# Layer 1 scatter passes resized, sum schedule and final-phase loading retuned, and the hand-over from overlapped to final sums simplified

A Trainium2 kernel in raw Bass, reviewed for correctness before it was run.

## The reference

~~~python
import numpy as np
import jax
import jax.numpy as jnp
def _softmax(x, axis=-1):
    return jax.nn.softmax(x, axis=axis)
def _gelu(x):
    return jax.nn.gelu(x, approximate=True)
def _silu(x):
    return jax.nn.silu(x)
def _sigmoid(x):
    return jax.nn.sigmoid(x)
def _layernorm(x, axis=-1, eps=1e-05):
    m = jnp.mean(x, axis=axis, keepdims=True)
    v = jnp.var(x, axis=axis, keepdims=True)
    return (x - m) / jnp.sqrt(v + eps)
def _scatter_add(tgt, idx, src, axis=0):
    return tgt.at[idx].add(src)
def _segment_sum(src, seg, n):
    return jax.ops.segment_sum(src, seg, n)
kernel_name = 'mk_gnn_preln_d2_gnn_r8_ed991d'
def setup_inputs(seed: int=0):
    np.random.seed(seed)
    _w = jnp.asarray
    def _rec_inputs():
        import jax
        import jax.numpy as jnp
        _gk = jax.random.key(seed)
        x = -0.000202 + 1 * jax.random.normal(jax.random.fold_in(_gk, 1), (12500, 128), jnp.float32)
        _s = jax.random.randint(jax.random.fold_in(_gk, 2), (100000,), 0, 12500, jnp.int32)
        _d = jax.random.randint(jax.random.fold_in(_gk, 3), (100000,), 0, 12500, jnp.int32)
        _loop = jnp.arange(12500, dtype=jnp.int32)
        src = jnp.concatenate([_s, _d, _loop])
        dst = jnp.concatenate([_d, _s, _loop])
        _o = jnp.argsort(dst, stable=True)
        src = src[_o]
        dst = dst[_o]
        edge_type_9 = jax.random.randint(jax.random.fold_in(_gk, 12), (212500,), 0, 9, jnp.int32)
        return (x, src, dst, edge_type_9)
    x, src, dst, edge_type_9 = _rec_inputs()
    def _L0_gnn_setup():
        import jax, jax.numpy as jnp
        import numpy as np
        NUM_EDGE_TYPES = 8
        HIDDEN = 128
        N_NODES = 6250
        N_EDGES = 75000
        def _gru_cell(x, h, W_ih, W_hh, b_ih, b_hh):
            H = h.shape[-1]
            gi = x @ W_ih.T + b_ih
            gh = h @ W_hh.T + b_hh
            i_r, i_z, i_n = (gi[:, :H], gi[:, H:2 * H], gi[:, 2 * H:])
            h_r, h_z, h_n = (gh[:, :H], gh[:, H:2 * H], gh[:, 2 * H:])
            r = jax.nn.sigmoid(i_r + h_r)
            z = jax.nn.sigmoid(i_z + h_z)
            n = jnp.tanh(i_n + r * h_n)
            return (1.0 - z) * n + z * h
        key = jax.random.key(seed)
        ks = jax.random.split(key, 10)
        H = HIDDEN
        h = jax.random.normal(ks[0], (N_NODES, H), dtype=jnp.float32)
        edge_index = jax.random.randint(ks[1], (2, N_EDGES), 0, N_NODES, dtype=jnp.int32)
        edge_type = jax.random.randint(ks[2], (N_EDGES,), 0, NUM_EDGE_TYPES + 1, dtype=jnp.int32)
        s = 1.0 / np.sqrt(H)
        W_msg = jax.random.uniform(ks[3], (H, H), jnp.float32, -s, s)
        b_msg = jax.random.uniform(ks[4], (H,), jnp.float32, -s, s)
        edge_embed = jax.random.normal(ks[5], (NUM_EDGE_TYPES + 1, H), dtype=jnp.float32)
        W_ih = jax.random.uniform(ks[6], (3 * H, H), jnp.float32, -s, s)
        W_hh = jax.random.uniform(ks[7], (3 * H, H), jnp.float32, -s, s)
        b_ih = jax.random.uniform(ks[8], (3 * H,), jnp.float32, -s, s)
        b_hh = jax.random.uniform(ks[9], (3 * H,), jnp.float32, -s, s)
        return {'h': h, 'edge_index': edge_index, 'edge_type': edge_type, 'num_nodes': N_NODES, 'W_msg': W_msg, 'b_msg': b_msg, 'edge_embed': edge_embed, 'W_ih': W_ih, 'W_hh': W_hh, 'b_ih': b_ih, 'b_hh': b_hh}
    _L0_gnn_all = _L0_gnn_setup()
    _L0_gnn_in = {k: v for k, v in _L0_gnn_all.items() if k in ('W_msg', 'b_msg', 'edge_embed', 'W_ih', 'W_hh', 'b_ih', 'b_hh')}
    del _L0_gnn_all
    def _L1_gnn_setup():
        import jax, jax.numpy as jnp
        import numpy as np
        N = 12500
        E = 200000
        F_IN = 128
        F_OUT = 128
        BN_EPS = 1e-05
        key = jax.random.key(seed)
        ks = jax.random.split(key, 8)
        x = jax.random.normal(ks[0], (N, F_IN), dtype=jnp.float32)
        edge_index = jax.random.randint(ks[1], (2, E), 0, N, dtype=jnp.int64)
        eps = jnp.zeros((), dtype=jnp.float32)
        lim1 = 1.0 / np.sqrt(F_IN)
        W1 = jax.random.uniform(ks[2], (F_OUT, F_IN), minval=-lim1, maxval=lim1, dtype=jnp.float32)
        b1 = jax.random.uniform(ks[3], (F_OUT,), minval=-lim1, maxval=lim1, dtype=jnp.float32)
        gamma = jnp.ones((F_OUT,), dtype=jnp.float32)
        beta = jnp.zeros((F_OUT,), dtype=jnp.float32)
        lim2 = 1.0 / np.sqrt(F_OUT)
        W2 = jax.random.uniform(ks[4], (F_OUT, F_OUT), minval=-lim2, maxval=lim2, dtype=jnp.float32)
        b2 = jax.random.uniform(ks[5], (F_OUT,), minval=-lim2, maxval=lim2, dtype=jnp.float32)
        return {'x': x, 'edge_index': edge_index, 'eps': eps, 'W1': W1, 'b1': b1, 'gamma': gamma, 'beta': beta, 'W2': W2, 'b2': b2}
    _L1_gnn_all = _L1_gnn_setup()
    _L1_gnn_in = {k: v for k, v in _L1_gnn_all.items() if k in ('eps', 'W1', 'b1', 'gamma', 'beta', 'W2', 'b2')}
    del _L1_gnn_all
    return {'x': x, 'src': src, 'dst': dst, 'edge_type_9': edge_type_9, 'L0_gnn_W_msg': _L0_gnn_in['W_msg'], 'L0_gnn_b_msg': _L0_gnn_in['b_msg'], 'L0_gnn_edge_embed': _L0_gnn_in['edge_embed'], 'L0_gnn_W_ih': _L0_gnn_in['W_ih'], 'L0_gnn_W_hh': _L0_gnn_in['W_hh'], 'L0_gnn_b_ih': _L0_gnn_in['b_ih'], 'L0_gnn_b_hh': _L0_gnn_in['b_hh'], 'L1_gnn_eps': _L1_gnn_in['eps'], 'L1_gnn_W1': _L1_gnn_in['W1'], 'L1_gnn_b1': _L1_gnn_in['b1'], 'L1_gnn_gamma': _L1_gnn_in['gamma'], 'L1_gnn_beta': _L1_gnn_in['beta'], 'L1_gnn_W2': _L1_gnn_in['W2'], 'L1_gnn_b2': _L1_gnn_in['b2']}
def reference(x, src, dst, edge_type_9, L0_gnn_W_msg, L0_gnn_b_msg, L0_gnn_edge_embed, L0_gnn_W_ih, L0_gnn_W_hh, L0_gnn_b_ih, L0_gnn_b_hh, L1_gnn_eps, L1_gnn_W1, L1_gnn_b1, L1_gnn_gamma, L1_gnn_beta, L1_gnn_W2, L1_gnn_b2):
    import jax
    import jax.numpy as jnp
    def _L0_gnn_ref(h, edge_index, edge_type, num_nodes, W_msg, b_msg, edge_embed, W_ih, W_hh, b_ih, b_hh):
        import jax, jax.numpy as jnp
        import numpy as np
        NUM_EDGE_TYPES = 8
        HIDDEN = 128
        N_NODES = 6250
        N_EDGES = 75000
        def _gru_cell(x, h, W_ih, W_hh, b_ih, b_hh):
            H = h.shape[-1]
            gi = x @ W_ih.T + b_ih
            gh = h @ W_hh.T + b_hh
            i_r, i_z, i_n = (gi[:, :H], gi[:, H:2 * H], gi[:, 2 * H:])
            h_r, h_z, h_n = (gh[:, :H], gh[:, H:2 * H], gh[:, 2 * H:])
            r = jax.nn.sigmoid(i_r + h_r)
            z = jax.nn.sigmoid(i_z + h_z)
            n = jnp.tanh(i_n + r * h_n)
            return (1.0 - z) * n + z * h
        src = edge_index[0]
        dst = edge_index[1]
        src_h = h[src] @ W_msg.T + b_msg
        emb = edge_embed[jnp.clip(edge_type, 0, NUM_EDGE_TYPES)]
        msg = src_h + emb
        messages = jax.ops.segment_sum(msg, dst, num_segments=num_nodes)
        h_new = _gru_cell(messages, h[:num_nodes], W_ih, W_hh, b_ih, b_hh)
        result = jnp.zeros_like(h).at[:num_nodes].set(h_new)
        return result
    def _L1_gnn_ref(x, edge_index, eps, W1, b1, gamma, beta, W2, b2):
        import jax, jax.numpy as jnp
        import numpy as np
        N = 12500
        E = 200000
        F_IN = 128
        F_OUT = 128
        BN_EPS = 1e-05
        row, col = (edge_index[0], edge_index[1])
        agg = jax.ops.segment_sum(x[col], row, num_segments=x.shape[0])
        h = (1.0 + eps) * x + agg
        h = h @ W1.T + b1
        mu = jnp.mean(h, axis=0)
        var = jnp.mean(jnp.square(h - mu), axis=0)
        h = (h - mu) * jax.lax.rsqrt(var + BN_EPS) * gamma + beta
        h = jax.nn.relu(h)
        return h @ W2.T + b2
    edge_index = jnp.stack([src, dst])
    h = jnp.maximum(_layernorm(x, axis=-1), 0.0)
    x = x + _L0_gnn_ref(h, edge_index, edge_type_9, 12500, L0_gnn_W_msg, L0_gnn_b_msg, L0_gnn_edge_embed, L0_gnn_W_ih, L0_gnn_W_hh, L0_gnn_b_ih, L0_gnn_b_hh)
    h = jnp.maximum(_layernorm(x, axis=-1), 0.0)
    x = x + _L1_gnn_ref(h, edge_index, L1_gnn_eps, L1_gnn_W1, L1_gnn_b1, L1_gnn_gamma, L1_gnn_beta, L1_gnn_W2, L1_gnn_b2)
    return x
_drawn_inputs = setup_inputs
def setup_inputs(seed=0):
    import zlib
    import numpy as np
    out = dict(_drawn_inputs(seed))
    spreads = {'L1_gnn_gamma': (1.0, 0.2), 'L1_gnn_beta': (0.0, 0.285)}
    factors = {'L0_gnn_b_ih': 6.479, 'L0_gnn_b_hh': 7.439, 'L1_gnn_b1': 8.0}
    for name, (base, spread) in spreads.items():
        noise = np.random.default_rng([zlib.crc32(name.encode()), seed]).standard_normal(out[name].shape)
        drawn = base * np.exp(spread * noise) if base else spread * noise
        out[name] = jnp.asarray(drawn.astype(out[name].dtype))
    for name, factor in factors.items():
        out[name] = (out[name] * factor).astype(out[name].dtype)
    return out
~~~

## The kernel before

This version passed the check below.

Parts that the change does not touch are left out, as marked.

~~~python
from contextlib import ExitStack
import concourse.bass as bass
from concourse import mybir
N, F, E, TYPES = 12500, 128, 212500, 9
P = 128
BLOCKS = -(-N // P)
NPAD = BLOCKS * P
COLS = 1664
EPAD = COLS * P
TILES = EPAD // P
TPP = TILES // P
STEPS = E // P + BLOCKS
CH = 16
PAIRS = -(-STEPS // (2 * CH))
CHUNKS = 2 * PAIRS
STEPS_P = CHUNKS * CH
G = 4
GPC = CH // G
GROUPS = STEPS_P // G
TGROUPS = TILES // G
TCHUNKS = TILES // CH
TB = TILES // P
RGROUPS = 2 * GPC
BATCH = 8 * CH
BGROUPS = BATCH // G
BATCHES = TILES // BATCH
LEAD = 3
GATHERED = TGROUPS // RGROUPS * G * 16
RSLOTS = 4
BODIES = CHUNKS // RSLOTS
V_PIECES = 3
OH_V, OH_P = 7, 5
SB = -(-STEPS_P // P)
SW = SB * P
RW = 136
PIECES, HALVES = 3, 2
TROWS = HALVES * PIECES * TYPES
KEY = F
FAR = 255.0
NBK = BLOCKS + 1
PADNODE = BLOCKS * P
LNG = 7
LNW = LNG * P
LN_TURNS = BLOCKS // LNG
NBUF = 4
NHI, NLO = 13, 8
DCOLS = 8
DPIECE = P
DPIECES = COLS // DPIECE
DROWS, DW = DCOLS * NHI, DCOLS * NLO
DIG_AT = 3
NG = 2
GW = NG * P
TURNS = BLOCKS // NG
ACT_BLOCKS = 46
VG = 4
VGROUPS = (BLOCKS - ACT_BLOCKS) // VG
FIN = 7
WIDE = 4 * P
WTURNS = -(-NPAD // WIDE)
WSLOTS = 4
FINW = NPAD // FIN
PASSES = (896, 384, 256, 128)
SUM_RATE = (6, 4, 8)
NPASS = len(PASSES)
PADS = EPAD - E
USED = [n + BLOCKS for n in PASSES[:-1]] + [(PASSES[-1] * P - PADS) // P + BLOCKS]
SCHUNKS = [-(-(n + BLOCKS) // CH) for n in PASSES]
FIRST_C = [sum(SCHUNKS[:z]) for z in range(NPASS)]
TILES_BY = [sum(PASSES[:z + 1]) for z in range(NPASS)]
OV = FIRST_C[-1]
FCH = SCHUNKS[-1]
FBODIES = FCH // RSLOTS
XB = 10
XLAST = (BLOCKS - (FBODIES - 1) * RSLOTS * XB) // (FCH - FBODIES * RSLOTS)
XPIECES = 16 * -(-BLOCKS // XB)
XPARTS = (FBODIES - 1) * RSLOTS + FCH - FBODIES * RSLOTS
ALLC = OV + FCH
SUMS = ALLC * CH
SS = -(-SUMS // P)
ROWS_D = SUMS * P
def pick_phases():
    turns = TURNS // 2
    plan, at = [(0, 1, None, 0, 0), (1, turns, None, 0, 0), (turns, turns + 1, None, 0, 0)], turns + 1
    for z in range(NPASS - 1):
        a = -(-(-(-(TILES_BY[z] + BLOCKS) // CH)) // 2)
        assert at <= a
        plan.append((at, a, None, 0, 0))
        s, n, rate = FIRST_C[z], SCHUNKS[z], SUM_RATE[z]
        plan.append((a, a + 1, s, rate, rate))
        full = n // rate
        plan.append((a + 1, a + full, s + rate, rate, rate))
        at = a + full
        if n % rate:
            plan.append((at, at + 1, s + full * rate, n % rate, rate))
            at += 1
    assert at <= PAIRS
    plan.append((at, PAIRS, None, 0, 0))
    return [p for p in plan if p[1] > p[0]]
PICK_PHASES = pick_phases()
D_OWN = NPASS * DW
D_BLK = D_OWN + NPASS * NLO
D_COL = D_BLK + NPASS * DROWS
T_BLOCK, T_SLOT, T_NEED, T_PICK, T_END = 0, SB, 32, 32 + SB, 64
TABR = T_END + G
LN_EPS = 1e-5
BN_EPS = 1e-5
CF = {}
for _name, _width in (("ident", P), ("ones", P), ("before", P), ("iota", P), ("iota_p", 1), ("thr", NBK), ("node", NBK),
                      ("blk", NBK), ("step", SS), ("done", SS), ("lneps", 1), ("bneps", 1), ("pad", RW),
                      ("diag", DCOLS * NLO), ("own_hi", NHI), ("piece", 3)):
    CF[_name] = (sum(w for _, w in CF.values()), _width)
CF_W = sum(w for _, w in CF.values())
def build_gnn(nc, x, edges, dst_next, weights, bias_cols, embed, b_msg, b2, eps1, consts, out):
    f32, i32, bf16 = mybir.dt.float32, mybir.dt.int32, mybir.dt.bfloat16
    ALU, ACT, AX = mybir.AluOpType, mybir.ActivationFunctionType, mybir.AxisListType
    ds = bass.ds
    ctx = ExitStack()
    with ctx:
        ctx.enter_context(nc.allow_non_contiguous_dma(reason="small step tables"))
        ctx.enter_context(nc.allow_low_precision(reason="sums of indices into int32: exact below 2**24"))
        def sb(name, shape, dt=f32):
            return ctx.enter_context(nc.sbuf_tensor("sb_" + name, shape, dt))
        held = {}
        def S(name):
            if name not in held:
                held[name] = ctx.enter_context(nc.semaphore(name))
            return held[name]
        def wait(engine, name, value):
            if not isinstance(value, int) or value > 0:
                engine.wait_ge(S(name), value)
        def plain(engine):
            engine.sem_inc(S("passed"), 1)
        table_d = nc.dram_tensor("msg_table", (NPAD + 1, F), f32).ap()
        packed_d = nc.dram_tensor("packed_edges", (TILES, P), i32).ap()
        tables_d = nc.dram_tensor("step_tables", (TABR, P), i32).ap()
        needs_d = nc.dram_tensor("step_tile_groups", (SB, P // G), i32).ap()
        sumrow_d = nc.dram_tensor("sum_block_offsets", (SS * P,), i32).ap()
        loc_d = nc.dram_tensor("step_targets", (SW, P), bf16).ap()
        rows_d = nc.dram_tensor("rows_by_src", (ROWS_D, RW), f32).ap()
        x1_d = nc.dram_tensor("x_after_layer0", (NPAD, F), f32).ap()
        H = sb("H", [P, NPAD])
        Y = sb("Y", [P, NPAD + (G - 1) * P])
# ... lines 144 to 150 left out
        posE = sb("posE", [P, TILES], i32)
        rowtab = sb("rowtab", [97, max(STEPS_P, SUMS)], i32)
        steprow, slotrow, sumrow = rowtab[0:1, 0:STEPS_P], rowtab[32:33, 0:STEPS_P], rowtab[96:97, 0:SUMS]
        needrow, endrow = rowtab[64:65, 0:GROUPS], rowtab[64:65, GROUPS:GROUPS + TGROUPS]
# ... lines 155 to 176 left out
        ps = ctx.enter_context(nc.psum_tensor("ps", [P, 8, 512], f32))
# ... lines 178 to 181 left out
        def yv(k, dt):
            return Y[:, k * COLS:(k + 1) * COLS].bitcast(dt) if dt is not f32 else Y[:, k * COLS:(k + 1) * COLS]
        raw_dst, raw_src, raw_typ, packed, nxt = (yv(k, i32) for k in range(5))
        dblk, hi_b = yv(5, bf16)[:, 0:COLS], yv(5, bf16)[:, COLS:2 * COLS]
# ... lines 186 to 213 left out
        fin_stats = stepE[:, 0:WTURNS * 6]
        at = [0]
        def small(n, dt=f32):
            v = smalls[:, at[0]:at[0] + n]
            at[0] += n
            return v if dt is f32 else v.bitcast(dt)
        part_d = small(NBK)
        start_d = small(NBK)
# ... lines 222 to 253 left out
        TW = PIECES * TYPES
# ... lines 255 to 282 left out
        def sum_loop(engine, body):
            with engine.Fori(0, FBODIES) as j:
                for r in range(RSLOTS):
                    body(j * RSLOTS, j, r)
            for r in range(FCH - FBODIES * RSLOTS):
                body(FBODIES * RSLOTS, FBODIES, r)
        def wide_loop(engine, body):
            for k in range(WSLOTS):
# ... lines 291 to 295 left out
        def rows_used(r):
            return 16 * len(range(r, OV, 2)) if r < 2 else 0
        def rows_turn(s, k):
            return (s - k) * 8 + 16
        def pick_loop(engine, body, unrolled=0):
            for a, b, s0, n, rate in PICK_PHASES:
                def pair(j):
                    for k in range(2):
                        half = rate // 2
                        sums = [((j - a) * rate + s0 + i, (s0 + i) % 2) for i in range(half * k, min(half * k + half, n))] if n else []
                        own = b <= TURNS // 2 or (b == TURNS // 2 + 1 and k < TURNS % 2)
                        body(j, k, sums, s0 if j is a and k == 0 and s0 in FIRST_C else None, own)
                if b - a == 1 or b <= unrolled:
                    for j in range(a, b):
                        pair(j)
                else:
                    with engine.Fori(a, b) as j:
                        pair(j)
        @block.sync
        def _(sp):
# ... lines 316 to 372 left out
            for z in range(NPASS):
                for c in range(USED[z] // CH, SCHUNKS[z]):
                    q = max(0, USED[z] - c * CH)
                    sp.dma_start(rows_d.rearrange("(c p k) w -> c p k w", p=P, k=CH)[FIRST_C[z] + c][:, q:CH, :],
                                 const("pad").unsqueeze(1).to_broadcast([P, CH - q, RW])).then_inc(S("pads_out"), 16)
                    fixed += 16
# ... lines 379 to 387 left out
            def relay(j, r):
                m = j * RGROUPS + r
                sp.wait_ge(S(f"ring_dma{r}"), j * (G * 16) + G * 16)
                nc.sync.sem_inc(S("tiles_in"), 1)
                if not isinstance(m, int) or m >= LEAD:
                    last = sp.value_load(endrow[:, ds(m - LEAD, 1)], min_val=1, max_val=GROUPS)
                    sp.wait_ge(S("agg_done"), last)
# ... lines 395 to 397 left out
            for r in range(RGROUPS):
                relay(0, r)
                if r == 0:
                    pad_tile(0, 0)
                    sp.wait_ge(S("pads_out"), fixed + 16)
                    pad_tile(1, 0)
                else:
                    pad_tiles(r)
            with sp.Fori(1, padded // RGROUPS) as j:
# ... lines 407 to 420 left out
            def x1_out(i):
                x1v = x1_d.rearrange("(b p) f -> p b f", p=P)
                sp.wait_ge(S("x1_kept"), i + 1)
                sp.dma_start(x1v[:, ds(i * NG, NG), :], H[:, ds(i * GW, GW)].rearrange("p (b f) -> p b f", f=F)) \
                    .then_inc(S("x1_out"), 16)
            cell_in(0, 0)
# ... lines 427 to 449 left out
                    sp.wait_ge(S(f"ring_dma{r}"), GATHERED + TILES_BY[z] // (RGROUPS * G) * G * 16)
            def srows_in(s, k):
                sp.dma_start(srows[k].rearrange("p a w -> p (a w)"), rows_v[ds(s, 1), :, :].rearrange("a p w -> (a p) w")) \
                    .then_inc(S(f"rows_in{k}"), 16)
            sp.wait_ge(S("x1_kept"), TURNS)
            sp.wait_ge(S("loc_out"), 16)
            loc_in(0, 0)
            loc_in(1, 1)
            def feed(j, k, sums, first, own):
                c = j * 2 + k
                if first in FIRST_C:
                    z = FIRST_C.index(first)
                    landed(z)
                    for s, h in ((first, first % 2), (first + 1, 1 - first % 2)):
                        wait(sp, "sum_done", (s - 1) * GPC)
                        srows_in(s, h)
                if not (isinstance(c, int) and c + 2 >= CHUNKS):
                    sp.wait_ge(S("pick_oh"), (c + 1) * GPC)
                    loc_in(c + 2, k)
                for s, h in sums:
                    after = [FIRST_C[z + 1] for z in range(NPASS - 1) if isinstance(s, int) and s < FIRST_C[z + 1]]
                    if not (isinstance(s, int) and s + 2 >= after[0]):
                        sp.wait_ge(S("sum_done"), (s + 1) * GPC)
                        srows_in(s + 2, h)
            pick_loop(sp, feed)
            sp.wait_ge(S("picked"), GROUPS)
            landed(NPASS - 1)
            def rows_in(c, r):
                sp.dma_start(rrows[r].rearrange("p a w -> p (a w)"), rows_v[ds(c + OV, 1), :, :].rearrange("a p w -> (a p) w")) \
                    .then_inc(S(f"rows_in{r}"), 16)
            x1v = x1_d.rearrange("(b p) f -> p b f", p=P)
            ov = out.rearrange("(b p) f -> p b f", p=P)
            def fin_in(i, n=RSLOTS * XB):
                for a in range(0, n, XB):
                    w = min(XB, n - a)
                    sp.dma_start(H[:, ds(i * (RSLOTS * XB * F) + a * F, w * F)].rearrange("p (b f) -> p b f", f=F),
                                 x1v[:, ds(i * (RSLOTS * XB) + a, w), :]).then_inc(S("fin_x"), 16)
            sp.wait_ge(S("sum_done"), OV * GPC)
            for r in range(RSLOTS):
                rows_in(r, r)
            fin_in(0)
            def next_rows(j):
                for r in range(RSLOTS):
                    sp.wait_ge(S("sum_done"), ((j - 1) * RSLOTS + r + 3) * GPC + OV * GPC)
                    rows_in(j * RSLOTS + r, r)
            with sp.Fori(1, FBODIES - 1) as j:
                next_rows(j)
                fin_in(j)
            next_rows(FBODIES - 1)
            fin_in(FBODIES - 1, BLOCKS - (FBODIES - 1) * RSLOTS * XB)
            for r in range(FCH - FBODIES * RSLOTS):
                sp.wait_ge(S("sum_done"), ((FBODIES - 1) * RSLOTS + r + 3) * GPC + OV * GPC)
                rows_in(FBODIES * RSLOTS + r, r)
            for i in range(FIN):
                sp.wait_ge(S("out_ready"), -(-((i + 1) * FINW) // WIDE))
                sp.dma_start(ov[:, i * (BLOCKS // FIN):(i + 1) * (BLOCKS // FIN), :],
                             H[:, i * FINW:(i + 1) * FINW].rearrange("p (b f) -> p b f", f=F)).then_inc(S("out_done"), 16)
            sp.wait_ge(S("out_done"), FIN * 16)
        @block.gpsimd
        def _(pool):
            pool.wait_ge(S("flag_set"), 1)
            unsorted = pool.value_load(flag[0:1, 0:1], min_val=0, max_val=1)
            with pool.If(unsorted == 0):
                pool.wait_ge(S("packed_out"), 16)
            with pool.If(unsorted != 0):
                with pool.Fori(0, COLS // G) as n:
                    pool.wait_ge(S("sort_pos"), n + 1)
                    plain(pool)
                    for q in range(G):
                        pool.indirect_dma_start(
# ... lines 520 to 541 left out
            def gather(b, h):
                pool.wait_ge(S("idx_ready"), b + 1)
                for g in range(BGROUPS):
# ... lines 545 to 548 left out
                    for q in range(G):
                        pool.indirect_dma_start(out=ring[:, r * G + q, 0:F], out_offset=None, in_=table_d[:, :],
                                                in_offset=bass.IndirectOffsetOnAxis(
                                                    ap=idxslot[:, h, g * G + q:g * G + q + 1], axis=0)) \
                            .then_inc(S(f"ring_dma{r}"), 16)
                    if g == BGROUPS // 2 and not (isinstance(b, int) and b == BATCHES - 1):
                        place_idx(b + 1, 1 - h, srcI)
            pool.wait_ge(S("tab_pad"), 16)
# ... lines 557 to 566 left out
            def scatter(b, h):
                pool.wait_ge(S("idx_ready"), BATCHES + b + 1)
                for g in range(BGROUPS):
# ... lines 570 to 572 left out
                    for q in range(G):
                        pool.indirect_dma_start(
                            out=rows_d[:, :], out_offset=bass.IndirectOffsetOnAxis(
                                ap=idxslot[:, h, g * G + q:g * G + q + 1], axis=0),
                            in_=ring[:, r * G + q, :], in_offset=None).then_inc(S(f"ring_dma{r}"), 16)
                    if g == BGROUPS // 2 and not (isinstance(b, int) and b == BATCHES - 1):
                        place_idx(b + 1, 1 - h, posE)
            pool.wait_ge(S("pads_out"), 16 * sum(SCHUNKS[z] - USED[z] // CH for z in range(NPASS)) + NPASS * BLOCKS * 32)
            pool.wait_ge(S("posE_ready"), 1)
            place_idx(0, 0, posE)
            batch_loop(scatter)
            def key_onehots(c0, j, r):
                k = r % 2
                pool.wait_ge(S(f"rows_in{r}"), j * 16 + 16 + rows_used(r))
                pool.wait_ge(S("sum_done"), (c0 + r + 1 + OV) * GPC)
                plain(pool)
                for q in range(OH_V, OH_V + OH_P):
# ... lines 590 to 593 left out
        def _(act):
# ... lines 595 to 633 left out
            for f, (dst_t, total) in enumerate(((srcI, TILES), (locE, SW), (typE, SW))):
                for a in range(4):
                    w = min(512, total - a * 512)
                    act.wait_ge(S("fields_T"), f * 4 + a + 1)
                    nc.scalar.copy(dst_t[:, a * 512:a * 512 + w], bank((f % 2) * 4 + a)[:, 0:w]).then_inc(S("fields_moved"), 1)
# ... lines 639 to 663 left out
            for g in range(GPC):
                move_counts(g, g % 2)
                if g >= 2:
                    clear_banks(g, g)
                else:
                    act.wait_ge(S("counts_moved"), g + 1)
                    zero_counts(g).then_inc(S("counts_zero"), 1)
# ... lines 671 to 733 left out
            def key_onehots(c0, j, r):
                k = r % 2
                act.wait_ge(S(f"rows_in{r}"), j * 16 + 16 + rows_used(r))
                act.wait_ge(S("sum_done"), (c0 + r + 1 + OV) * GPC)
                for q in range(OH_V + OH_P, CH):
                    o = nc.scalar.activation(oh[:, k, q, :], iota_f, ACT.Abs, bias=rrows[r][:, q, KEY:KEY + 1], scale=-1.0)
# ... lines 740 to 743 left out
                for g in range(GPC):
                    act.wait_ge(S("bank_free"), (c0 + r + OV) * GPC + g + 1)
                    nc.scalar.copy(bank(r % 2 * GPC + g), zeros_b[:, :]).then_inc(S("bank_zero"), 1)
            sum_loop(act, key_onehots)
            def lin1(i, k, w):
                w = w if w == WIDE else N - (WTURNS - 1) * WIDE
                act.wait_ge(S("lin1_ps"), i + 1)
                nc.scalar.activation(Y[:, ds(i * WIDE, w)], bank(4 + k)[:, 0:w], ACT.Identity, bias=bcol[:, 6:7]) \
# ... lines 752 to 762 left out
        def _(dve):
# ... lines 764 to 866 left out
            link(vs.tensor_tensor(tile_f, const("step")[:, 0:SB], bstep_d, ALU.subtract))
            link(vs.tensor_scalar(tile_i, tile_f, float(TILES - 1), None, ALU.min))
            vs.tensor_scalar(slot_i, tile_i, 2 * CH - 1, None, ALU.bitwise_and)
            vs.tensor_scalar(pslot_i, tile_i, CH - 1, None, ALU.bitwise_and)
# ... lines 871 to 880 left out
            vs.tensor_copy(tables_f[:, T_BLOCK:T_BLOCK + SB], boff_f)
            vs.tensor_scalar(tables_f[:, T_END:T_END + G], end_i, float(GROUPS), None, ALU.min)
            vs.tensor_scalar(tables_f[:, T_SLOT:T_SLOT + SB], slot_i, float(RW), None, ALU.mult)
            vs.tensor_scalar(tables_f[:, T_PICK:T_PICK + SB], pslot_i, float(P), None, ALU.mult)
# ... lines 885 to 922 left out
            LOC, SRC, VAL = fld[4], fld[3], fld[5]
# ... lines 924 to 957 left out
            for z in range(NPASS):
                m = vs.tensor_scalar(base_s[:, z, :], firsts3[:, z, :], float(FIRST_C[z] * CH), float(P), ALU.add, ALU.mult)
            m.then_inc(S("base_s"), 1)
            link(vs.tensor_scalar(fldi[3], fldi[0], 15, None, ALU.bitwise_and))
            vs.tensor_copy(VAL, fldi[3]).then_inc(S("field"), 1)
            lastv = lastrow
            for z in range(NPASS):
                last = firsts3[64:65, z, 1:NBK]
                vs.tensor_scalar(lastv[:, 0, z * BLOCKS:(z + 1) * BLOCKS], last, float(FIRST_C[z] * CH - 1), None, ALU.add)
                link(vs.tensor_scalar(lastv[:, 1, z * BLOCKS:(z + 1) * BLOCKS], last, float(FIRST_C[z] * CH - 2), 0.0,
                                      ALU.add, ALU.max))
            dve.wait_ge(S("starts_ps_s"), 1)
            low = digits[64:65, 0:2 * NPASS * BLOCKS].bitcast(i32).rearrange("p (a b) -> p a b", a=2)
# ... lines 971 to 1000 left out
            def layer0(j, k, ranks=True):
                c = j * 2 + k
                offs = group_offsets(c)
                for g in range(GPC):
                    n = c * GPC + g
                    if ranks:
# ... lines 1007 to 1013 left out
                        block_sums(n + 1, (g + 1) % G)
                    if g == 2 and not (isinstance(c, int) and c == CHUNKS - 1):
                        step_onehots(c + 1, 1 - k)
                    if isinstance(n, int) and n == 0:
                        dve.wait_ge(S("y_zero"), 1)
                    dve.wait_ge(S("agg_done"), n + 1)
# ... lines 1020 to 1069 left out
            def cell_turn(i, k, j=None):
                first, last = (i, i) if isinstance(i, int) else (4, TURNS - 1)
                o = 1 - k
                gate, blend, add = last < TURNS, first >= 1 and last - 1 < TURNS, first >= 2 and last - 2 < TURNS
                var, keep = first >= 3 and last - 3 < TURNS, first >= 4
                if keep:
                    dve.wait_ge(S("bn3"), i - 3)
# ... lines 1077 to 1103 left out
                if var:
                    dve.wait_ge(S("bn2"), i - 2)
                    dve.wait_ge(S("x1_stats"), i - 3) if keep else None
                    plain(dve)
                    for b in range(NG):
# ... lines 1109 to 1128 left out
            def norm_relu(i):
                v = H[:, (ACT_BLOCKS + i * VG) * P:(ACT_BLOCKS + (i + 1) * VG) * P]
                dve.wait_ge(S("h2_scaled"), i + 1)
                vs.tensor_scalar(v, v, 0.0, None, ALU.max).then_inc(S("h2_vec"), 1)
            dve.wait_ge(S("x1_stored"), 1)
            dve.wait_ge(S("rstdn_ready"), 1)
# ... lines 1135 to 1149 left out
            def sum_keys(s, k, g):
                if g == 0:
                    dve.wait_ge(S(f"rows_in{k}"), rows_turn(s, k))
                wait(dve, "sum_done", (s - 1) * GPC + g + 1)
                vs.tensor_tensor(skeys[g].rearrange("p (q e) -> p q e", e=P),
                                 srows[k][:, g * G:(g + 1) * G, KEY:KEY + 1].to_broadcast([P, G, P]),
                                 iota_f.unsqueeze(1).to_broadcast([P, G, P]), ALU.is_equal).then_inc(S("key_oh_v"), 1)
            def sum_add(s, g, offs):
                n = s * GPC + g
                dve.wait_ge(S("sum_done"), n + 1)
                wait(dve, "bank_free", n)
                yb = Y[:, ds(offs[g], 512)]
                vs.tensor_tensor(yb, yb, bank(GPC + g), ALU.add).then_inc(S("bank_free"), 1)
            def picks_and_sums(j, k, sums, first, own):
                layer1_pick(j, k)
                if own:
                    own_rows(j * 2 + k, k)
                offs = []
                for i, (s, h) in enumerate(sums):
                    offs.append(group_offsets(s, sumrow, (regs, regs_o)[i % 2]))
                    for g in range(GPC):
                        sum_keys(s, h, g)
                        if i:
                            sum_add(sums[i - 1][0], g, offs[i - 1])
                for g in range(GPC if sums else 0):
                    sum_add(sums[-1][0], g, offs[-1])
            dve.wait_ge(S("steprow_in"), 96)
            pick_loop(dve, picks_and_sums)
            def key_onehots(c0, j, r, piece):
                k = r % 2
                dve.wait_ge(S(f"rows_in{r}"), j * 16 + 16 + rows_used(r))
                dve.wait_ge(S("sum_done"), (c0 + r + 1 + OV) * GPC)
                a, b = (piece * 2 + 1 if piece else 0), piece * 2 + 3
                vs.tensor_tensor(oh[:, k, a:b, :], rrows[r][:, a:b, KEY:KEY + 1].to_broadcast([P, b - a, P]),
                                 iota_f.unsqueeze(1).to_broadcast([P, b - a, P]), ALU.is_equal).then_inc(S("key_oh_v"), 1)
            b2_blocks = b2b[:, :].unsqueeze(1)
            def add_b2(i, r):
                if r == 0:
                    dve.wait_ge(S("fin_x"), XPIECES if isinstance(i, int) and i == FBODIES - 1 else i * 64 + 64)
                w = XLAST if isinstance(i, int) and i == FBODIES - 1 else XB
                v = H[:, ds(i * (RSLOTS * XB * F) + r * w * F, w * F)].rearrange("p (b f) -> p b f", f=F)
                vs.tensor_tensor(v, v, b2_blocks.to_broadcast([P, w, F]), ALU.add).then_inc(S("b2_added"), 1)
            def layer1_sum(c0, j, r):
                offs = group_offsets(c0 + r + OV, sumrow)
                for g in range(GPC):
                    n = (c0 + r + OV) * GPC + g
                    if g < V_PIECES and not (isinstance(c0, int) and c0 + r == FCH - 1):
                        if r < RSLOTS - 1:
                            key_onehots(c0, j, r + 1, g)
                        else:
                            key_onehots(c0 + RSLOTS, j + 1, 0, g)
                    dve.wait_ge(S("sum_done"), n + 1 + 2 * GPC)
                    dve.wait_ge(S("bank_free"), n + 2 * GPC)
                    yb = Y[:, ds(offs[g], 512)]
                    vs.tensor_tensor(yb, yb, bank(r % 2 * GPC + g), ALU.add).then_inc(S("bank_free"), 1)
                if not (isinstance(j, int) and j == 0):
                    add_b2(j - 1, r)
            dve.wait_ge(S("picked"), GROUPS)
            dve.wait_ge(S("sum_done"), (OV + 2) * GPC)
            nc.vector.sem_inc(S("bank_free"), 2 * GPC)
            for piece in range(V_PIECES):
                key_onehots(0, 0, 0, piece)
            for r in range(RSLOTS):
                layer1_sum(0, 0, r)
            with dve.Fori(1, FBODIES) as j:
                for r in range(RSLOTS):
                    layer1_sum(j * RSLOTS, j, r)
            for r in range(FCH - FBODIES * RSLOTS):
                layer1_sum(FBODIES * RSLOTS, FBODIES, r)
            def lin1_stats(i, k, w):
                w = w if w == WIDE else N - (WTURNS - 1) * WIDE
                dve.wait_ge(S("lin1"), i + 1)
                vs.bn_stats(fin_stats[:, ds(i * 6, 6)], Y[:, ds(i * WIDE, w)]).then_inc(S("lin1_stats"), 1)
            wide_loop(dve, lin1_stats)
            dve.wait_ge(S("lin1_stats"), WTURNS)
            link(vs.bn_aggr(fin_mv, fin_stats))
            vs.tensor_scalar(negmu, fin_mv[:, 0:1], -1.0, None, ALU.mult)
            nc.vector.sem_inc(S("fin_var"), 1)
            dve.wait_ge(S("bsd_ready"), 1)
            link(vs.reciprocal(brs, bsd))
            link(vs.tensor_tensor(scale_c, brs, bcol[:, 7:8], ALU.mult))
            vs.scalar_tensor_tensor(out=shift_c, in0=negmu, scalar=scale_c, in1=bcol[:, 8:9],
                                    op0=ALU.mult, op1=ALU.add).then_inc(S("bn_ready"), 1)
            def final(i, k, w):
                dve.wait_ge(S("lin2_ps"), i + 1)
                o = H[:, ds(i * WIDE, w)]
                vs.tensor_tensor(o, o, bank(k)[:, 0:w], ALU.add).then_inc(S("out_ready"), 1)
            dve.wait_ge(S("b2_added"), XPARTS)
            wide_loop(dve, final)
        @block.tensor
        def _(pe):
            mm = nc.tensor.matmul
# ... lines 1242 to 1292 left out
            for f, (src_f, need) in enumerate(((fld[3], 1), (fld[4], 2), (fld[5], 3))):
                pe.wait_ge(S("field"), need)
                if f == 1:
                    pe.wait_ge(S("src_counted"), 1)
                    for z in range(NPASS):
                        o = bank(7 if z < 2 else 3)[:, 256 + z % 2 * NBK:256 + (z % 2 + 1) * NBK]
                        m = mm(o, digits[0:DROWS, D_COL + z:D_COL + z + 1].to_broadcast([DROWS, P]),
                               const("before")[0:DROWS, 0:NBK], start=True, stop=True)
                    m.then_inc(S("starts_ps_s"), 1)
                for a in range(4):
                    if f >= 2:
                        pe.wait_ge(S("fields_moved"), (f - 2) * 4 + a + 1)
                    for s in range(a * 4, min(a * 4 + 4, SB if f else TB)):
                        o = nc.tensor.transpose(bank((f % 2) * 4 + a)[:, s % 4 * P:(s % 4 + 1) * P],
                                                src_f[:, s * P:(s + 1) * P], ident)
# ... lines 1308 to 1329 left out
            def sum_rows(g, k, n):
                for q in range(G):
                    s = g * G + q
                    o = bank(1 + g)[:, 0:P] if q == 0 else ps[:, 1 + g, ds(rel(g, q), P)]
                    tile = pe.snap(slots[s], min_val=0, max_val=(2 * CH - 1) * RW)
                    mm(o, oh[:, k, s, :], ringf[:, ds(tile, F)], start=False, stop=True, skip_group_check=True)
# ... lines 1336 to 1338 left out
            def count_types(g, k, n):
                pe.wait_ge(S("counts_zero"), n + 1)
                t = 5 + g % 2
                for q in range(G):
                    s = g * G + q
                    o = bank(t)[0:TROWS, 0:P] if q == 0 else ps[0:TROWS, t, ds(rel(g, q), P)]
                    m = mm(o, type_cols(k, s, q * HALVES // G), ohb[:, k, s, 1:2 * P:2],
                           start=False, stop=True, skip_group_check=True)
# ... lines 1347 to 1353 left out
            def layer0(j, k, ranks=True, fresh=None):
# ... lines 1355 to 1358 left out
                for g in range(GPC):
                    n = c * GPC + g
                    count_types(g, k, n)
                    if ranks:
                        if not isinstance(n, int) or n > 0:
                            pe.wait_ge(S("rank_read"), n)
                            rank_after((g + 3) % G).then_inc(S("rank_counted"), 1)
                        if fresh is not None and g == 0:
                            mm(rank_ps, ident, base_s[:, fresh, :], start=True, stop=True)
                        pe.wait_ge(S("blk_ready"), n + 1)
# ... lines 1369 to 1377 left out
            for z in range(NPASS):
                a, b = (TILES_BY[z] - PASSES[z]) // (2 * CH), TILES_BY[z] // (2 * CH)
                layer0(a, 0, fresh=z)
                layer0(a, 1)
# ... lines 1382 to 1444 left out
            def overlapped_sum(s, h):
                step_offsets(s, sumrow)
                for g in range(GPC):
                    pe.wait_ge(S("key_oh_v"), s * GPC + g + 1)
                    wait(pe, "bank_free", (s - 1) * GPC + g + 1)
                    mm(bank(GPC + g)[:, P:], zeros_b[:, 0:P], zeros_b[:, P:], start=True, stop=True)
                    for q in range(G):
                        o = bank(GPC + g)[:, 0:P] if q == 0 else ps[:, GPC + g, ds(rel(g, q), P)]
                        m = mm(o, srows[h][:, g * G + q, 0:F], skeys[g][:, q * P:(q + 1) * P],
                               start=q == 0, stop=True, skip_group_check=True)
                    m.then_inc(S("sum_done"), 1)
            def picks_and_sums(j, k, sums, first, own):
                picks(j, k, own)
                if first == 0:
                    pe.wait_ge(S("h2_done"), TURNS)
                for s, h in sums:
                    overlapped_sum(s, h)
            pe.wait_ge(S("steprow_in"), 96)
            pe.wait_ge(S("h2_act"), ACT_BLOCKS // 2)
            pe.wait_ge(S("h2_vec"), VGROUPS)
            pick_loop(pe, picks_and_sums, TURNS // 2)
            def layer1_sum(c0, j, r):
                k = r % 2
                step_offsets(c0 + r + OV, sumrow)
                for g in range(GPC):
                    if g * G < OH_V:
                        pe.wait_ge(S("key_oh_v"), (c0 + r + 1) * V_PIECES + OV * GPC)
                    if (g + 1) * G > OH_V:
                        pe.wait_ge(S("key_oh_p"), c0 + r + 1)
                    if (g + 1) * G > OH_V + OH_P:
                        pe.wait_ge(S("key_oh_a"), c0 + r + 1)
                    pe.wait_ge(S("bank_zero"), (c0 + r) * GPC + g + 1)
                    for q in range(G):
                        s = g * G + q
                        o = bank(r % 2 * GPC + g)[:, 0:P] if q == 0 else ps[:, r % 2 * GPC + g, ds(rel(g, q), P)]
                        m = mm(o, rrows[r][:, s, 0:F], oh[:, k, s, :], start=False, stop=True, skip_group_check=True)
                    m.then_inc(S("sum_done"), 1)
            pe.wait_ge(S("bank_clear"), TGROUPS + GPC)
            pe.wait_ge(S("bank_free"), OV * GPC)
            nc.tensor.sem_inc(S("sum_done"), 2 * GPC)
            sum_loop(pe, layer1_sum)
            pe.wait_ge(S("bank_free"), (ALLC + 2) * GPC)
            def lin1(i, k, w):
                wait(pe, "lin1", i - WSLOTS + 1)
                mm(bank(4 + k)[:, 0:w], wT[:, 7, :], Y[:, ds(i * WIDE, w)], start=True, stop=True).then_inc(S("lin1_ps"), 1)
            wide_loop(pe, lin1)
            def lin2(i, k, w):
                pe.wait_ge(S("z_ready"), i + 1)
                wait(pe, "out_ready", i - WSLOTS + 1)
                for b in range(w // P):
                    m = mm(bank(k)[:, b * P:(b + 1) * P], fin_z[k][:, b * P:(b + 1) * P], wT[:, 8, :], start=True, stop=True)
                m.then_inc(S("lin2_ps"), 1)
            wide_loop(pe, lin2)
def shape_constants(np):
    c = np.zeros((P, CF_W), np.float32)
    def put(name, value):
        a, w = CF[name]
        c[:, a:a + w] = value
    put("ident", np.eye(P))
    put("ones", 1.0)
    put("before", np.triu(np.ones((P, P)), 1))
    put("iota", np.arange(P))
    put("iota_p", np.arange(P)[:, None])
    put("thr", np.arange(NBK) - 0.5)
    put("node", np.arange(NBK) * P - 0.5)
    put("blk", np.arange(NBK))
    steps = np.arange(SS) * P + np.arange(P)[:, None]
    put("step", steps)
    put("done", -(BLOCKS - 1.0) * sum((steps >= FIRST_C[z] * CH) for z in range(1, NPASS)))
    put("lneps", LN_EPS)
    put("bneps", BN_EPS)
    put("pad", np.where(np.arange(RW) == KEY, FAR, 0.0))
# ... lines 1517 to 1521 left out
def kernel(x, src, dst, edge_type_9, L0_gnn_W_msg, L0_gnn_b_msg, L0_gnn_edge_embed, L0_gnn_W_ih, L0_gnn_W_hh,
# ... lines 1523 to 1528 left out
    def edge_rows(v, pad):
        return np.concatenate([a(v).astype(np.int32), np.full(EPAD - len(v), pad, np.int32)]).reshape(P, COLS)
    w_ih, w_hh = a(L0_gnn_W_ih), a(L0_gnn_W_hh)
    mats = [a(L0_gnn_W_msg)] + [w_ih[k * F:(k + 1) * F] for k in range(3)] + [w_hh[k * F:(k + 1) * F] for k in range(3)] \
# ... lines 1533 to 1547 left out
    args = [nc.dram_tensor(n, v.shape, mybir.dt.from_np(v.dtype), kind="ExternalInput").ap() for n, v in arrays.items()]
    out = nc.dram_tensor("out_x", (NPAD, F), mybir.dt.float32, kind="ExternalOutput").ap()
# ... lines 1550 to 1553 left out
~~~

## The change

The change rebalances the four source-sorted passes of layer 1 to 384, 640, 384 and 256 tiles, so that summing starts as soon as the own rows are done and overlaps more of the picking. `SUM_RATE` becomes a list of (pairs, rate) segments per pass, and `pick_phases` lays these out back to back within each pass, up to the last pair. The final phase now has 23 chunks, so `XB` falls to 5 and each residual load becomes two half-sized DMAs. The two blocking waits between the overlapped and the final sums are dropped, so that the engines flow from one phase into the next.

~~~diff
--- before.py
+++ after.py
@@ -59,10 +59,10 @@
 WIDE = 4 * P
 WTURNS = -(-NPAD // WIDE)
 WSLOTS = 4
 FINW = NPAD // FIN
-PASSES = (896, 384, 256, 128)
-SUM_RATE = (6, 4, 8)
+PASSES = (384, 640, 384, 256)
+SUM_RATE = (((PAIRS, 4),), ((PAIRS, 4),), ((5, 4), (2, 6)))
 NPASS = len(PASSES)
 PADS = EPAD - E
 USED = [n + BLOCKS for n in PASSES[:-1]] + [(PASSES[-1] * P - PADS) // P + BLOCKS]
 SCHUNKS = [-(-(n + BLOCKS) // CH) for n in PASSES]
@@ -70,11 +70,10 @@
 TILES_BY = [sum(PASSES[:z + 1]) for z in range(NPASS)]
 OV = FIRST_C[-1]
 FCH = SCHUNKS[-1]
 FBODIES = FCH // RSLOTS
-XB = 10
+XB = 5
 XLAST = (BLOCKS - (FBODIES - 1) * RSLOTS * XB) // (FCH - FBODIES * RSLOTS)
-XPIECES = 16 * -(-BLOCKS // XB)
 XPARTS = (FBODIES - 1) * RSLOTS + FCH - FBODIES * RSLOTS
 ALLC = OV + FCH
 SUMS = ALLC * CH
 SS = -(-SUMS // P)
@@ -83,18 +82,21 @@
     turns = TURNS // 2
     plan, at = [(0, 1, None, 0, 0), (1, turns, None, 0, 0), (turns, turns + 1, None, 0, 0)], turns + 1
     for z in range(NPASS - 1):
         a = -(-(-(-(TILES_BY[z] + BLOCKS) // CH)) // 2)
-        assert at <= a
         plan.append((at, a, None, 0, 0))
-        s, n, rate = FIRST_C[z], SCHUNKS[z], SUM_RATE[z]
-        plan.append((a, a + 1, s, rate, rate))
-        full = n // rate
-        plan.append((a + 1, a + full, s + rate, rate, rate))
-        at = a + full
-        if n % rate:
-            plan.append((at, at + 1, s + full * rate, n % rate, rate))
-            at += 1
+        at, s, end = max(a, at), FIRST_C[z], FIRST_C[z + 1]
+        for pairs, rate in SUM_RATE[z]:
+            full = min(pairs, (end - s) // rate)
+            lone = int(s == FIRST_C[z])
+            if lone:
+                plan.append((at, at + 1, s, rate, rate))
+            plan.append((at + lone, at + full, s + lone * rate, rate, rate))
+            at, s = at + full, s + full * rate
+            if full < pairs and s < end:
+                plan.append((at, at + 1, s, end - s, rate))
+                at, s = at + 1, end
+        assert s == end
     assert at <= PAIRS
     plan.append((at, PAIRS, None, 0, 0))
     return [p for p in plan if p[1] > p[0]]
 PICK_PHASES = pick_phases()
@@ -479,12 +481,11 @@
                     .then_inc(S(f"rows_in{r}"), 16)
             x1v = x1_d.rearrange("(b p) f -> p b f", p=P)
             ov = out.rearrange("(b p) f -> p b f", p=P)
             def fin_in(i, n=RSLOTS * XB):
-                for a in range(0, n, XB):
-                    w = min(XB, n - a)
-                    sp.dma_start(H[:, ds(i * (RSLOTS * XB * F) + a * F, w * F)].rearrange("p (b f) -> p b f", f=F),
-                                 x1v[:, ds(i * (RSLOTS * XB) + a, w), :]).then_inc(S("fin_x"), 16)
+                for h in range(2):
+                    sp.dma_start(H[:, ds(i * (RSLOTS * XB * F) + h * (n // 2 * F), n // 2 * F)].rearrange("p (b f) -> p b f", f=F),
+                                 x1v[:, ds(i * (RSLOTS * XB) + h * (n // 2), n // 2), :]).then_inc(S("fin_x"), 16)
             sp.wait_ge(S("sum_done"), OV * GPC)
             for r in range(RSLOTS):
                 rows_in(r, r)
             fin_in(0)
@@ -1184,9 +1185,9 @@
                                  iota_f.unsqueeze(1).to_broadcast([P, b - a, P]), ALU.is_equal).then_inc(S("key_oh_v"), 1)
             b2_blocks = b2b[:, :].unsqueeze(1)
             def add_b2(i, r):
                 if r == 0:
-                    dve.wait_ge(S("fin_x"), XPIECES if isinstance(i, int) and i == FBODIES - 1 else i * 64 + 64)
+                    dve.wait_ge(S("fin_x"), i * 32 + 32)
                 w = XLAST if isinstance(i, int) and i == FBODIES - 1 else XB
                 v = H[:, ds(i * (RSLOTS * XB * F) + r * w * F, w * F)].rearrange("p (b f) -> p b f", f=F)
                 vs.tensor_tensor(v, v, b2_blocks.to_broadcast([P, w, F]), ALU.add).then_inc(S("b2_added"), 1)
             def layer1_sum(c0, j, r):
@@ -1204,9 +1205,8 @@
                     vs.tensor_tensor(yb, yb, bank(r % 2 * GPC + g), ALU.add).then_inc(S("bank_free"), 1)
                 if not (isinstance(j, int) and j == 0):
                     add_b2(j - 1, r)
             dve.wait_ge(S("picked"), GROUPS)
-            dve.wait_ge(S("sum_done"), (OV + 2) * GPC)
             nc.vector.sem_inc(S("bank_free"), 2 * GPC)
             for piece in range(V_PIECES):
                 key_onehots(0, 0, 0, piece)
             for r in range(RSLOTS):
@@ -1479,9 +1479,8 @@
                         o = bank(r % 2 * GPC + g)[:, 0:P] if q == 0 else ps[:, r % 2 * GPC + g, ds(rel(g, q), P)]
                         m = mm(o, rrows[r][:, s, 0:F], oh[:, k, s, :], start=False, stop=True, skip_group_check=True)
                     m.then_inc(S("sum_done"), 1)
             pe.wait_ge(S("bank_clear"), TGROUPS + GPC)
-            pe.wait_ge(S("bank_free"), OV * GPC)
             nc.tensor.sem_inc(S("sum_done"), 2 * GPC)
             sum_loop(pe, layer1_sum)
             pe.wait_ge(S("bank_free"), (ALLC + 2) * GPC)
             def lin1(i, k, w):
~~~

## The check

The check is the build for the chip, then a run in the instruction-level simulator with its race detector on. The run must end, and the outputs must be finite and agree with the reference within bounds. The ways it can end:

A. it passes
B. a data race: two accesses to the same memory (SBUF, PSUM or DRAM) that nothing orders, a PSUM bank conflict among them
C. a semaphore race: a wait that different increments can meet, or an increment or clear that is not ordered with a wait and can change what the wait sees
D. deadlock or hang: instructions wait on each other for ever, whether the build finds the cycle, the simulator stops, or the run times out
E. NaN or inf turns up in an output or on the way
F. wrong values: finite, but they differ from the reference by more than the check allows
G. a read of memory that was never written or still holds another tile's data, or an access out of bounds
H. the build refuses the kernel: no space, an operand or instruction that the hardware rules do not allow, or a check of the builder such as low-precision accumulation
I. the chip stops the program with an error

## The review, before the run

**Constants.** The passes still total 1664 tiles, and every boundary (384, 1024, 1408) is a multiple of 128. `landed` and the PE pass loops therefore divide exactly. `SCHUNKS` = 31, 47, 31, 23; `FIRST_C` = 0, 31, 78, 109; `OV` = 109; `FCH` = 23; `ALLC` stays 132. The five pad DMAs, `SS` and `ROWS_D` do not change.

**Phases.**
- Pass 0 runs (25,26), (26,32), (32,33) and covers s = 0..30.
- Pass 1 runs (36,37), (37,47), (47,48) and covers 31..77.
- Pass 2 runs (48,49), (49,53), (53,54), (54,55) and covers 78..108.

The plan ends at 55 = `PAIRS`. Each s appears once, with slot parity s % 2. In the `Fori` phases the prefetch `srows_in(s + 2, h)` reaches at most 29, 76 and 99, inside each pass. The last pair is unrolled, so both `after[0]` and `c + 2 >= CHUNKS` see integers.

**Deadlock at `landed`.** Pair 36 follows 1152 steps against 1122 needed. Pair 48 follows 1536 against 1506. Pair 25 is far past what pass 0 needs. SP has already loaded the targets for the two chunks in hand. No cycle found.

**Earlier start on Y.** Own rows end at c = 48, in pair 24. PE still does `pe.wait_ge(S("h2_done"), TURNS)` at `first == 0`, so `sum_add` is ordered after them through `sum_done`.

**Final phase.** `rows_used` gives 880 and 864, matching 55 and 54 loads. `fin_in` brings 20 blocks per trip and 18 in the last, as two halves of 9. `i * 32 + 32` ends at 160, the exact total. `add_b2` covers 4·20 + 3·6 = 98 blocks, and `XPARTS` = 19 matches.

`fin_in(j)` can be issued before `fin_in(j-1)` is known to have landed, and both increment `fin_x`. The old version had the same shape and passed.

**Hand-over, `bank_free`.** DVE's +8 is no longer behind the wait for `sum_done` ≥ 444. The last `sum_add` starts only at `bank_free` ≥ 435, so at most one real increment is missing when the +8 fires. ACT clears bank 4+g at 441+g, which still needs real count 433+g. That is the right group, so this half holds by value.

**Hand-over, `sum_done`.** This place deserves the least trust. PE now goes from the last `overlapped_sum` through `bank_clear` straight to `nc.tensor.sem_inc(S("sum_done"), 2 * GPC)`. The Trainium skill's PSUM page says that a sequencer instruction waits only for earlier engine instructions to be dispatched. Its increment, with no wait that covers the matmul and no drain before it, is therefore no completion signal for a matmul.

`bank_clear` comes from the pick drain and does not depend on sums 107 and 108. The last guard on PE is `bank_free` ≥ (108−1)·4+3+1 = 432. So 432 sum groups are surely complete at that point, and groups 432..435 may still be in flight.

The bare increment can take `sum_done` from 432 to 440. DVE's `dve.wait_ge(S("sum_done"), n + 1)` for n = 432..435 asks for 433..436. Each of these can be met either by its own matmul or by the +8. If the +8 meets it, DVE reads banks 4..7 while PE is still accumulating there.

SP's `sp.wait_ge(S("sum_done"), OV * GPC)` = 436, which guards the row-buffer hand-over, can be met early in the same way.

The removed pair closed both doors. PE waited for `bank_free` ≥ 436, so every such DVE wait had passed before the +8. DVE waited for 444 before its own +8. No remaining line orders PE's +8 after the last matmuls' completion; only queue order does. If the simulator counts a standalone increment as following earlier completions on its engine, the version passes.

**Other users of the +8.** The one-hot waits at 440 still need PE's increment. That follows `bank_clear` ≥ 420, so `oh` and banks 0..3 are free. The waits at 444 and above need every real increment.

**Numerics and build.** Only the summation order changes; no new operand forms appear.

Chances: A 0.37, B 0.09, C 0.43, D 0.03, E 0.01, F 0.03, G 0.01, H 0.02, I 0.01.

Forecast: C

## The result

The version failed with a semaphore race.

~~~text
SemaphoreRace: PE (I-52213) increments semaphore 152:sum_done from 436 to 444 and is not ordered after DVE (I-12446)'s wait for it >= 433, which can be met by PE (I-52082) (incremented it to 433) and also by this update: on hardware the wait may pass after either.
~~~

## The repair

A later version passed the same check. Against the failing version:

~~~diff
--- before.py
+++ after.py
@@ -1200,18 +1200,19 @@
                         else:
                             key_onehots(c0 + RSLOTS, j + 1, 0, g)
                     dve.wait_ge(S("sum_done"), n + 1 + 2 * GPC)
                     dve.wait_ge(S("bank_free"), n + 2 * GPC)
                     yb = Y[:, ds(offs[g], 512)]
                     vs.tensor_tensor(yb, yb, bank(r % 2 * GPC + g), ALU.add).then_inc(S("bank_free"), 1)
                 if not (isinstance(j, int) and j == 0):
                     add_b2(j - 1, r)
             dve.wait_ge(S("picked"), GROUPS)
+            dve.wait_ge(S("sum_done"), (OV + 2) * GPC)
             nc.vector.sem_inc(S("bank_free"), 2 * GPC)
             for piece in range(V_PIECES):
                 key_onehots(0, 0, 0, piece)
             for r in range(RSLOTS):
                 layer1_sum(0, 0, r)
             with dve.Fori(1, FBODIES) as j:
                 for r in range(RSLOTS):
                     layer1_sum(j * RSLOTS, j, r)
             for r in range(FCH - FBODIES * RSLOTS):
@@ -1474,18 +1475,19 @@
                     if (g + 1) * G > OH_V + OH_P:
                         pe.wait_ge(S("key_oh_a"), c0 + r + 1)
                     pe.wait_ge(S("bank_zero"), (c0 + r) * GPC + g + 1)
                     for q in range(G):
                         s = g * G + q
                         o = bank(r % 2 * GPC + g)[:, 0:P] if q == 0 else ps[:, r % 2 * GPC + g, ds(rel(g, q), P)]
                         m = mm(o, rrows[r][:, s, 0:F], oh[:, k, s, :], start=False, stop=True, skip_group_check=True)
                     m.then_inc(S("sum_done"), 1)
             pe.wait_ge(S("bank_clear"), TGROUPS + GPC)
+            pe.wait_ge(S("bank_free"), OV * GPC)
             nc.tensor.sem_inc(S("sum_done"), 2 * GPC)
             sum_loop(pe, layer1_sum)
             pe.wait_ge(S("bank_free"), (ALLC + 2) * GPC)
             def lin1(i, k, w):
                 wait(pe, "lin1", i - WSLOTS + 1)
                 mm(bank(4 + k)[:, 0:w], wT[:, 7, :], Y[:, ds(i * WIDE, w)], start=True, stop=True).then_inc(S("lin1_ps"), 1)
             wide_loop(pe, lin1)
             def lin2(i, k, w):
                 pe.wait_ge(S("z_ready"), i + 1)
~~~

## Which parts matter

Each of these was run through the same check:

- only the part of the repair at lines 1209 to 1209 (from `nc.vector.sem_inc(S("bank_free"), 2 * GPC)`) of the failing version: failed with a semaphore race, as before
- only the part of the repair at lines 1483 to 1483 (from `nc.tensor.sem_inc(S("sum_done"), 2 * GPC)`) of the failing version: failed with a semaphore race ("SemaphoreRace: PE (I-52214) waits for semaphore $203 bank_free >= 436, which can be met by DVE (I-12447) (incremented it to 433), DVE (I-12454) (incremented it to 434), DVE (I-12461) (incremented it to 435), DVE (I-12468) (incremented it to 436) and also by DVE (I-12447) (incremented it to 433), DVE (I-12454) (incremented it to 434), DVE (I-12461) (incremented it to 435), DVE (I-12474) (incremented it to 444): on hardware the wait may pass after either.")

## Why

**The fault.** The change deleted two waits that stood directly before two bare increments. On PE it removed `pe.wait_ge(S("bank_free"), OV * GPC)` before `nc.tensor.sem_inc(S("sum_done"), 2 * GPC)`. On DVE it removed `dve.wait_ge(S("sum_done"), (OV + 2) * GPC)` before `nc.vector.sem_inc(S("bank_free"), 2 * GPC)`.

**The arithmetic.** `OV` is 109, so the last overlapped chunk is s = 108 and its groups are n = 432 to 435. In `sum_add`, DVE runs `dve.wait_ge(S("sum_done"), n + 1)`, which asks for 433 to 436. The wait at 433 in the message is the one for s = 108, g = 0.

On PE, the last guard tied to DVE's progress is `wait(pe, "bank_free", (s - 1) * GPC + g + 1)` with s = 108 and g = 3, which is 432. At 432, DVE has finished the adds of chunk 107 and no more is known. Its waits at 433 to 436 may all still be pending.

Behind that guard PE issues the last of chunk 108's four matmul groups, waits for `bank_clear`, and issues the +8. In the shown code `bank_clear` has no link to the adds of chunk 108. The wait at 433 can thus be met by the group's own last matmul or by the +8.

The values 436 and 444 show that in the simulated run all real increments had landed first. The checker still objected, so it does not take queue order on PE as proof that the matmuls completed before the bare increment.

**The repair.** Both lines are needed, as the runs of parts show.
- With only DVE's wait restored, PE's +8 is as free as before, and the check fails as before.
- With only PE's wait restored, that wait for `bank_free` ≥ 436 can be met by DVE's own unguarded +8, which raises the count to 444. The race moves to `bank_free`.

With both, the order is a chain. PE waits for `bank_free` 436, which only the real adds can reach, because DVE's +8 now sits behind `sum_done` ≥ 444. Once 436 is reached, every add of chunk 108 has finished, so every DVE wait up to 436 has passed and every matmul behind it is complete. Then PE adds 8, which takes the count to 444, and DVE adds its own 8.

There is no cycle, since the adds of chunk 108 need at most 436 on `sum_done` and 435 on `bank_free`.

This is a cure: the early release is impossible afterwards, not merely unreported.

**What has nothing to do with it.** The new `PASSES`, `SUM_RATE`, `pick_phases`, `XB`, `fin_in` and the new `fin_x` counts stay as they were in the version that passed.

**Not settled.** Each message printed here holds one report, so no run shows whether the unguarded +8 on `bank_free` would have been reported in the failing version by itself. The second partial run lists two ways to meet the wait at 436: the four real DVE increments, or the first three with the +8 in place of the fourth. That wait on PE is absent from the failing version, so this run does not settle the question.

## On a chip

Harm is possible on a chip: the Trainium skill's PSUM page says that sequencer instructions, semaphore operations among them, wait only for earlier engine instructions to be dispatched, so the +8 could release DVE's adds while PE still writes banks 4 to 7. By the same page that can mean a bank collision, with status 1004 and wrong data read. How often the timing would allow it is not shown, and nothing was run on a chip.

## The review in hindsight

The review forecast C and named the exact semaphore, increment and wait. The deciding step was to look for the last line on PE that depends on DVE's progress: "The last guard on PE is `bank_free` ≥ (108−1)·4+3+1 = 432". Set against DVE's waits at 433 to 436, it leaves exactly the four that the +8 can also meet, and the message names the first of them. It also ruled out `bank_clear` as ordering the +8, ruled out queue order for the chip while leaving open how the simulator counts it, and said why the removed pair had worked.

Its example of 432 going to 440 is a possible order on hardware; the simulator's own run went from 436 to 444. That does not change the argument.

The step "at most one real increment is missing when the +8 fires" follows from DVE's wait for 435, and it agrees with the run with only PE's wait restored, where the +8 stands in for the last real increment alone. The wait reported there does not exist in the failing version, so the verdict "this half holds by value" was neither confirmed nor refuted by a run.

## What to carry to other kernels

Before removing a wait that stands in front of a bare semaphore increment, list every wait with a threshold that both the real increments before the jump and the jump itself can meet, and for each find the line that shows that it has passed or that those real increments are complete. For matmuls in front of a bare increment, earlier place in the same engine's queue is no such line unless a wait that covers them or a drain stands between: the PSUM page says a sequencer increment does not by itself signal that a matmul completed, and the checker agreed. Where two engines hand over by jumping two counters, test the guards as a pair, since restoring either one alone still failed here.
